# A change to a kernel

A Trainium2 kernel in Tile. Each change is traced through the code before it is run; then its result is given, and at the end why.

## The inputs

From the reference program:

~~~python
kernel_name = 'mk_adaln_d2_jaxref_r4_f5d11f'
~~~

The reference program's inputs, by name, type and shape:

~~~text
L0_attn_x: float32 [8, 512, 256]
L0_attn_norm_w: float32 [256]
L0_attn_Wq: float32 [256, 256]
L0_attn_Wk: float32 [256, 256]
L0_attn_Wv: float32 [256, 256]
L0_attn_Wqf: float32 [16, 16]
L0_attn_Wkf: float32 [16, 16]
L0_attn_Wout: float32 [512, 256]
L0_ffn_W_r: float32 [256, 256]
L0_ffn_W_k: float32 [256, 256]
L0_ffn_W_v: float32 [256, 256]
L0_ffn_mu_r: float32 [256]
L0_ffn_mu_k: float32 [256]
L0_c: float32 [8, 256]
L0_wmod: float32 [256, 1536]
L1_attn_w_qkv: float32 [256, 768]
L1_attn_w_proj: float32 [256, 256]
L1_attn_b_proj: float32 [256]
L1_ffn_w1_w: float32 [1024, 256]
L1_ffn_w1_s: float32 [1024]
L1_ffn_w2_w: float32 [1024, 256]
L1_ffn_w2_s: float32 [1024]
L1_ffn_h1_w: float32 [1024, 1024]
L1_ffn_h1_s: float32 [1024]
L1_ffn_h2_w: float32 [1024, 1024]
L1_ffn_h2_s: float32 [1024]
L1_ffn_w3_w: float32 [256, 1024]
L1_ffn_w3_s: float32 [256]
L1_c: float32 [8, 256]
L1_wmod: float32 [256, 1536]
~~~

## The kernel

This version passes the check below. Parts that the changes do not touch are left out, as marked.

~~~python
from contextlib import ExitStack
import concourse.bass as bass
import concourse.tile as tile
from concourse import mybir
from concourse.masks import make_identity
from concourse._compat import with_exitstack
FP = mybir.dt.float32
BF = mybir.dt.bfloat16
FR = mybir.dt.float32r
I32 = mybir.dt.int32
AF = mybir.ActivationFunctionType
ALU = mybir.AluOpType
AX = mybir.AxisListType
PSUM = bass.MemoryType.PSUM
P = 128
B, T, D = 8, 512, 256
H, HD = 16, 16
NTB = T // P
NC = D // P
# ... lines 20 to 23 left out
BIG = 3.0e38
PAD = (24, 32)
def bcast(ap, shape, axis):
    return ap.unsqueeze(axis).to_broadcast(list(shape))
@with_exitstack
def adaln_two_layers_kernel(ctx: ExitStack, tc: tile.TileContext, t, out):
    nc = tc.nc
    const = ctx.enter_context(tc.tile_pool(name="const", bufs=1))
    def load(pool, name, shape, src, eng=None):
# ... lines 33 to 46 stand in the diff
    nc.vector.memset(eps5, 1e-5)
    eps6 = const.tile([P, 1], FP, name="eps6", tag="eps6")
    nc.vector.memset(eps6, 1e-6)
    one = const.tile([P, 1], FP, name="one", tag="one")
    nc.vector.memset(one, 1.0)
    half = const.tile([P, 2], FP, name="half", tag="half")
    nc.vector.memset(half, 0.0)
# ... lines 54 to 109 stand in the diff
        mv = pool.tile([P, NTB, 2], FP, name="mv", tag="mv", bufs=2)
        sd = pool.tile([P, NTB], FP, name="sd", tag="sd", bufs=2)
        rstd = pool.tile([P, NTB], FP, name="rstd", tag="rstd", bufs=2)
        xn = pool.tile([P, NTB, D], FP, name="xn", tag="xn", bufs=bufs)
        for j in range(NTB):
            nc.vector.bn_stats(st[:, j, :], x[:, j, :])
            nc.vector.bn_aggr(mv[:, j, :], st[:, j, :])
        nc.scalar.activation(sd, mv[:, :, 1], AF.Sqrt, bias=eps5)
        nc.vector.reciprocal(rstd, sd)
        for j in range(NTB):
            nc.vector.tensor_scalar(
                xn[:, j, :], x[:, j, :], mv[:, j, 0:1], rstd[:, j : j + 1], ALU.subtract, ALU.mult
            )
        return xn
    def transposed(psum, src, put):
        for c in range(NC):
            ps = psum.tile([P, T], FP, name="mm", tag="mm")
            for j in range(NTB):
                nc.tensor.transpose(ps[:, j * P : (j + 1) * P], src[:, j, c * P : (c + 1) * P], ident)
            put(c, ps)
    def project(psum, w, col, src):
        ps = psum.tile([P, T], FP, name="mm", tag="mm")
        n = w.shape[1]
        for k in range(n):
            nc.tensor.matmul(
                ps, w[:, k, col : col + P], src[:, k, :T], start=(k == 0), stop=(k == n - 1)
            )
        return ps
    def project_rows(psum, src, w, put, col=0):
        n = w.shape[1]
        for j in range(0, NTB, 2):
            ps = psum.tile([P, 2, D], FP, name="mm", tag="mm")
            for i in range(2):
                for k in range(n):
                    nc.tensor.matmul(
                        ps[:, i, :],
                        src[:, k, (j + i) * P : (j + i + 1) * P],
                        w[:, k, col : col + D],
# ... lines 148 to 151 left out
    def mod_rows(pool, b, first, n, bufs=2):
        bc = pool.tile([P, n, D], FP, name="bc", tag="bc", bufs=bufs)
        nc.sync.dma_start(out=bc, in_=mod_dram[b, first : first + n, :].partition_broadcast(P))
        return bc
    def split(parts, src, rest=None):
        nc.vector.tensor_copy(parts[0], src)
        (rest or nc.vector).tensor_tensor(parts[1], src, parts[0].bitcast(FP), ALU.subtract)
    with ExitStack() as lctx:
        wp = lctx.enter_context(tc.tile_pool(name="w0", bufs=1))
        tok = lctx.enter_context(tc.tile_pool(name="tok0", bufs=1))
        fm = lctx.enter_context(tc.tile_pool(name="fm0", bufs=1))
        atp = lctx.enter_context(tc.tile_pool(name="at0", bufs=2))
        sc = lctx.enter_context(tc.tile_pool(name="sc0", bufs=3, space=PSUM))
        mm = lctx.enter_context(tc.tile_pool(name="mm0", bufs=2, space=PSUM))
        only0 = ExitStack()
# ... lines 167 to 172 stand in the diff
            nc.sync.dma_start(out=w, in_=t[name].rearrange("(k p) n -> p k n", p=P))
# ... lines 174 to 194 stand in the diff
            first, later = wmask[h0 : h0 + 64, 0, :], wmask[h0 : h0 + 64, 1, :]
            nc.gpsimd.affine_select(
                out=first, in_=first, pattern=[[-1, P]], compare_op=ALU.is_ge, fill=-1e30, base=0, channel_multiplier=1
            )
            nc.gpsimd.affine_select(
                out=later, in_=later, pattern=[[-1, P]], compare_op=ALU.is_ge, fill=-1e30, base=WIN, channel_multiplier=1
            )
            nc.gpsimd.affine_select(
                out=later, in_=later, pattern=[[1, P]], compare_op=ALU.is_ge, fill=-1e30, base=0, channel_multiplier=-1
            )
        hot = wp.tile([P, 2], FP, name="hot", tag="hot")
        for e in range(2):
            nc.vector.tensor_reduce(hot[:, e : e + 1], ident[:, 16 * (1 - e) :: 32], AX.X, ALU.add)
        hot2 = wp.tile([P, 2], FP, name="hot2", tag="hot2")
        nc.vector.tensor_scalar(hot2, hot, 2.0, None, ALU.mult)
        maxima = wp.tile([P, 8, P + 16], FP, name="maxima", tag="maxima")
# ... lines 211 to 217 stand in the diff
        def when(time, what):
            plan.append((min(time, END0) + STEP0 * max(time - END0, 0.0), len(plan), what))
# ... lines 220 to 226 stand in the diff
            nc.scalar.activation(held["r"], held["r"], AF.Exp, scale=-0.5)
        def better(held, var, add):
            r, v = held["r"], tok.tile([P, NTB], FP, name="rt", tag="rt", bufs=2)
            nc.vector.scalar_tensor_tensor(v, var, add, r, ALU.add, ALU.mult)
            nc.vector.tensor_tensor(v, v, r, ALU.mult)
            nc.vector.tensor_scalar(v, v, -0.5, 1.5, ALU.mult, ALU.add)
            nc.vector.tensor_tensor(r, r, v, ALU.mult)
        def normed(when, x, first, at_root, last, name, by_act=True):
            held = {}
            def stats(j):
                if j == 0:
                    held["st"] = tok.tile([P, NTB, 6], FP, name="st", tag="st", bufs=2)
                    held["mv"] = tok.tile([P, NTB, 2], FP, name="mv", tag="mv", bufs=2)
                nc.vector.bn_stats(held["st"][:, j, :], x()[:, j, :])
                nc.vector.bn_aggr(held["mv"][:, j, :], held["st"][:, j, :])
            def spread():
                better(held, held["mv"][:, :, 1], 1e-5)
                off = held["off"] = tok.tile([P, NTB], FP, name="off", tag="off", bufs=2)
                nc.vector.scalar_tensor_tensor(off, held["mv"][:, :, 0], -1.0, held["r"], ALU.mult, ALU.mult)
            def norm(j):
                if j == 0:
                    held["x"] = tok.tile([P, NTB, D], FP, name=name, tag=name)
                dst, src = held["x"][:, j, :], x()[:, j, :]
                r, off = held["r"][:, j : j + 1], held["off"][:, j : j + 1]
                if by_act:
                    nc.scalar.activation(dst, src, AF.Identity, bias=off, scale=r)
                else:
                    nc.vector.tensor_scalar(dst, src, r, off, ALU.mult, ALU.add)
            for j in range(NTB):
                when(first[j], lambda j=j: stats(j))
                when(last[j], lambda j=j: norm(j))
            when(at_root, lambda: root(held, held["mv"][:, :, 1], eps5))
            when(at_root + 0.25, spread)
            return held
        def prepare(b):
# ... lines 262 to 267 stand in the diff
            when(t0 - 24.5, fetch)
            ln = normed(
                when,
                lambda: xs0[b],
                [t0 - 21.3 + 0.3 * j for j in range(NTB)],
# ... lines 273 to 283 stand in the diff
                else:
                    nc.gpsimd.tensor_tensor(x, x, h, ALU.add)
            for i, at in enumerate((-16.5, -15.8, -11.9, -11.2)):
                when(t0 + at, lambda i=i: modulated(i))
            rms = {}
            def squares(j):
                if j == 0:
                    rms["ss"] = tok.tile([P, NTB], FP, name="ss", tag="ss", bufs=2)
                junk = tok.tile([P, T], BF, name="junk", tag="junk", bufs=2)[:, :D]
                nc.vector.tensor_tensor_reduce(
                    junk, ln["x"][:, j, :], ln["x"][:, j, :], 1.0 / D, 0.0, ALU.mult, ALU.add, rms["ss"][:, j : j + 1]
# ... lines 295 to 300 stand in the diff
            when(t0 - 13.7, lambda: root(rms, rms["ss"], eps6))
            when(t0 - 13.4, lambda: better(rms, rms["ss"], 1e-6))
            when(t0 - 12.6, scaled)
            def by_features(c):
                ps = held["hT", c] = mm.tile([P, T], FP, name="mm", tag="mm")
                for j in range(NTB):
                    nc.tensor.transpose(ps[:, j * P : (j + 1) * P], held["hr"][:, j, c * P : (c + 1) * P], ident)
            def kept_features(c):
                if c == 0:
                    hTs[b] = fm.tile([P, NC, T], FP, name="hT", tag="hT")
                nc.scalar.copy(hTs[b][:, c, :], held.pop(("hT", c)))
# ... lines 312 to 314 left out
            def projected(c, which):
                if which == "m":
                    ps = mm.tile([P, T], FP, name="mm", tag="mm")
                    nc.tensor.matmul(ps, wqk, held["q", c], start=True, stop=True)
                else:
                    ps = project(mm, wq if which == "q" else wk, c * P, hTs[b])
                held[which, c, "ps"] = ps
            def whole(c):
                held["q", c] = tok.tile([P, T], FP, name="qf", tag="flat", bufs=2)
                nc.vector.tensor_copy(held["q", c], held["q", c, "ps"])
            def apart(c, which, e):
                if e == 0:
                    ready[b, c, which] = fm.tile(
# ... lines 328 to 333 stand in the diff
                    AF.Identity,
                    bias=0.0 if bias is None else bias[:, e : e + 1],
                    scale=half[:, e : e + 1],
                )
            for c, which, at, *then in (
                (0, "q", -7.5, -4.5, -4.1), (0, "k", -6.5, -6.0, -5.75), (0, "m", -3.3, -3.05, -2.8),
                (1, "q", 4.85, 5.95, 7.4), (1, "k", 5.85, 6.2, 6.45), (1, "m", 7.5, 7.8, 8.1),
            ):
                when(t0 + at, lambda c=c, which=which: projected(c, which))
                if which == "q":
                    when(t0 + at + 0.5, lambda c=c: whole(c))
                for e in range(2):
                    when(t0 + then[e], lambda c=c, which=which, e=e: apart(c, which, e))
            def values_of(j):
                ps = held["v", j] = mm.tile([P, 2, D], FP, name="mm", tag="mm")
                for i in range(2):
                    for k in range(NC):
                        nc.tensor.matmul(
                            ps[:, i, :],
                            hTs[b][:, k, (j + i) * P : (j + i + 1) * P],
                            wv[:, k, :],
                            start=(k == 0),
                            stop=(k == NC - 1),
                        )
            def kept_values(j, e):
                vo, vs = vones[b % 2], vswap[b % 2]
                if e is None:
                    nc.scalar.copy(
                        vo[:, j : j + 2, :, 0:HD], held["v", j].rearrange("p j (h d) -> p j h d", d=HD)
                    )
                else:
# ... lines 365 to 371 stand in the diff
        def lin_scores(m, e, bank, p, ps):
            k, qm = ready[m // 2, m % 2, "k"], ready[m // 2, m % 2, "m"]
            o, mats = 0, []
            for kb in ((0,), (1,), (2, 3))[bank]:
                n = T - kb * P
                for i in range(2):
                    r = slice(64 * p + 32 * i, 64 * p + 32 * i + 32)
                    mats.append(
# ... lines 380 to 385 left out
            def post():
                at = ats[m, e, bank, p] = atp.tile(
# ... lines 388 to 390 left out
                for o0 in ((0,), (0,), (0, 256))[bank]:
                    d = at[:, :, o0 : o0 + P]
                    nc.gpsimd.affine_select(
                        out=d, in_=d, pattern=[[0, 2], [1, P]], compare_op=ALU.is_ge, fill=0.0,
# ... lines 395 to 397 left out
        def win_scores(m, h, p, ps):
            q, k = ready[m // 2, m % 2, "q"], ready[m // 2, m % 2, "k"]
            mats, posts = [], []
            for ii in range(4):
                for i in range(2):
                    for e in range(2):
# ... lines 404 to 406 left out
                        mats.append(
# ... lines 408 to 413 left out
                for i in range(2):
                    def post(i=i, ii=ii, blk=4 * h + ii):
                        junk = tok.tile([P, T], BF, name="junk", tag="junk", bufs=2)[:, :P]
                        col = 64 * p + 32 * i + 16
                        nc.vector.tensor_tensor_reduce(
                            junk, ps[:, i, ii * P : (ii + 1) * P], wmask[:, int(blk > 0), :], -1.0, BIG,
                            ALU.add, ALU.min, maxima[:, blk, col : col + 1],
                        )
                    posts.append(post)
            return mats, posts
        def shifted(m, e):
            b, c = m // 2, m % 2
            ps = sums["A", e] = mm.tile([P, T], FP, name="mm", tag="mm")
            here = slice(64 * e, 64 * e + 64)
            for i in range(8):
                nc.tensor.transpose(
                    ps[:, 64 * i : 64 * i + 64], maxima[here, i, 16 * e : 16 * e + P], ident[here, here]
                )
        def kept_shifted(m, e):
            qs = ready[m, "qs", e] = fm.tile([P, T], FP, name="qs", tag="qs", bufs=2)
            nc.vector.tensor_tensor(qs, sums["A", e], ready[m // 2, m % 2, "q"][:, e, :], ALU.add)
        def win_weights(m, h, p, ps):
            k = ready[m // 2, m % 2, "k"]
            mats = []
            for jj in range(4):
                j = 4 * h + jj
                n = min(P, T - 64 * j)
                for i in range(2):
                    for e in range(2):
                        r = slice(64 * p + 32 * i, 64 * p + 32 * i + 32)
                        mats.append(
                            lambda i=i, e=e, jj=jj, j=j, n=n, r=r: nc.tensor.matmul(
                                ps[64 * e : 64 * e + 64, i, jj * P : jj * P + n],
                                k[r, e, 64 * j : 64 * j + 64], ready[m, "qs", e][r, 64 * j : 64 * j + n],
# ... lines 448 to 450 left out
            def post():
                at = aws[m, h, p] = rp.tile([P, 2, T], FP, name="aw", tag="aw", bufs=4)
                n = T if h == 0 else T - 64
                nc.scalar.activation(at[:, :, :n], ps[:, :, :n], AF.Exp, scale=0.25)
                for e in range(2):
                    d = at[64 * e : 64 * e + 64].rearrange("p i (j q) -> p (i j) q", q=P)
                    cuts = [(d[:, :, :64], 1)]
                    if h == 0:
                        cuts.append((d[:, :, 64:], -1))
                    else:
                        cuts += [(d[:, 4 * i : 4 * i + 3, 64:], -1) for i in range(2)]
                    for d, sign in cuts:
                        nc.gpsimd.affine_select(
                            out=d, in_=d, pattern=[[0, d.shape[1]], [sign, 64]], compare_op=ALU.is_ge, fill=0.0,
# ... lines 465 to 468 left out
        def step(s):
            m, i = divmod(s, 10)
            todo = []
            if i in (0, 2, 4, 5, 7, 9):
                if m < 2 * B:
                    e, bank = divmod((0, 2, 4, 5, 7, 9).index(i), 3)
                    for p in range(2):
                        todo.append(lin_scores(m, e, bank, p, sc.tile([P, 2, T], FP, name="sc", tag="sc")))
            else:
                h, p = divmod((1, 3, 6, 8).index(i), 2)
                if m > 0:
                    todo.append(win_weights(m - 1, h, 1 - p, sc.tile([P, 2, T], FP, name="sc", tag="sc")))
                if m < 2 * B:
                    todo.append(win_scores(m, h, p, sc.tile([P, 2, T], FP, name="sc", tag="sc")))
            n = max([len(x) for x, _ in todo], default=0)
            w = 4 if n == 16 else 2
            for a in range(0, n, w):
                for mats, _ in todo:
                    for f in mats[a : a + w]:
                        f()
            posts = [f for _, posts in todo for f in posts]
# ... lines 490 to 493 left out
        def lin_values(m, e):
            b, c = divmod(m, 2)
            sums[m, e] = mm.tile([P, T], FP, name="mm", tag="mm")
            for kb in range(NTB):
                bank, o = ((0, 0), (1, 0), (2, 0), (2, 256))[kb]
                for g in range(NG):
                    nc.tensor.matmul(
                        sums[m, e][32 * g : 32 * g + 32, kb * P : T],
                        vones[b % 2][:, kb, c * 8 + 2 * g + e, :],
                        ats[m, e, bank, g // 2][:, g % 2, o : o + T - kb * P],
# ... lines 504 to 506 left out
        def win_values(m):
            b, c = divmod(m, 2)
            for e in range(2):
                sums[m, 2 + e] = mm.tile([P, T], FP, name="mm", tag="mm")
            for j in range(8):
                w = min(P, T - 64 * j)
                for e in range(2):
                    here = slice(64 * e, 64 * e + 64)
                    for g in range(NG):
                        v = (
                            vones[b % 2][here, j // 2, c * 8 + 2 * g + e, :]
                            if j % 2 == e
                            else vswap[b % 2][here, j // 2, c * 4 + g, :]
                        )
                        nc.tensor.matmul(
                            sums[m, 2 + e][32 * g : 32 * g + 32, 64 * j : 64 * j + w],
                            v,
                            aws[m, j // 4, g // 2][here, g % 2, (j % 4) * P : (j % 4) * P + w],
# ... lines 525 to 528 left out
        def kept_sums(m, i):
            ys = tok.tile([P, T], FP, name="ys", tag="ys", bufs=3)
            nc.scalar.copy(ys, sums[m, i])
            sums[m, i] = ys
        def by_tokens(m, i):
            ps = mm.tile([P, NTB, NG, 32], FP, name="mm", tag="mm")
            for j in range(NTB):
                nc.tensor.transpose(ps[:, j].rearrange("p g d -> p (g d)"), sums[m, i][:, j * P : (j + 1) * P], ident)
            sums[m, i] = ps
        def normalized(m, i):
            b, c = divmod(m, 2)
            e, n = i % 2, 2 * (i // 2) + c
            if e == 0:
                rows[b, n] = tok.tile([P, NTB, P], FP, name="rows", tag="rows", bufs=2)
            ps = sums.pop((m, i))
            rz = tok.tile([P, NTB, NG], FP, name="rz", tag="rz", bufs=2)
            if i < 2:
                nc.vector.tensor_scalar(rz, ps[:, :, :, HD], 1e-6, None, ALU.add)
# ... lines 547 to 549 left out
            nc.vector.tensor_tensor(
                rows[b, n].rearrange("p j (g e d) -> p j g e d", e=2, d=HD)[:, :, :, e, :],
                ps[:, :, :, 0:HD],
                bcast(rz, [P, NTB, NG, HD], 3),
                ALU.mult,
            )
        def finish(b):
            t0 = 20 * b
            held = {}
            def scaled_weights(i):
                bc = rp.tile([P, 1, D], FP, name="br", tag="br")
                nc.sync.dma_start(out=bc, in_=mod_dram[b, 2 + i : 3 + i, :].partition_broadcast(P))
                w, n = ((wout, 4), (wfv, 2))[i]
                held["w", i] = rp.tile([P, n, D], FP, name=f"ws{i}", tag=("xr", "ws1")[i])
                nc.gpsimd.tensor_tensor(held["w", i], w, bcast(bc[:, 0, :], [P, n, D], 1), ALU.mult)
            when(t0 + 26.0, lambda: scaled_weights(0))
            when(t0 + 41.2, lambda: scaled_weights(1))
            def features(c):
                ps = held["c", c] = mm.tile([P, T], FP, name="mm", tag="mm")
                for j in range(NTB):
                    nc.tensor.transpose(ps[:, j * P : (j + 1) * P], rows[b, c][:, j, :], ident)
            def kept_features(c):
                held["cat", c] = (rp if c else fm).tile([P, T], FP, name=f"cat{c}", tag=f"cat{c}", bufs=1 if c else 2)
                nc.scalar.copy(held["cat", c], held.pop(("c", c)))
            for c, at in enumerate((13.95, 23.95, 24.4, 34.4)):
                when(t0 + at, lambda c=c: features(c))
                when(t0 + at + 0.15, lambda c=c: kept_features(c))
            def token_product(key, w, n, src, j, i):
                if i == 0:
                    held[key] = mm.tile([P, 2, D], FP, name="mm", tag="mm")
                for k in range(n):
                    nc.tensor.matmul(
                        held[key][:, i, :],
                        src(k)[:, (j + i) * P : (j + i + 1) * P],
# ... lines 584 to 587 left out
            def added(j):
                x = xs0[b]
                nc.vector.tensor_tensor(x[:, j : j + 2, :], x[:, j : j + 2, :], held.pop("o"), ALU.add)
# ... lines 591 to 594 left out
            ln = normed(
                when,
                lambda: xs0[b],
                [t0 + i for i in (35.6, 35.8, 36.28, 36.29)],
                t0 + (36.5 if b < B - 1 else 37.0),
                [t0 + (37.4 if b < B - 1 else 37.6) + 0.15 * j for j in range(NTB)],
                "hr",
                b == B - 1,
            )
            def by_features(c):
                ps = held["hT", c] = mm.tile([P, T], FP, name="mm", tag="mm")
                for j in range(NTB):
                    nc.tensor.transpose(ps[:, j * P : (j + 1) * P], ln["x"][:, j, c * P : (c + 1) * P], ident)
            def modulated(c):
                if c == 0:
                    held["h"] = rp.tile([P, NC, T + 1], FP, name="hf", tag="hf")
                    nc.vector.memset(held["h"][:, :, 0:1], 0.0)
                nc.scalar.activation(
# ... lines 613 to 615 left out
                    bias=modf[:, 0, c, b : b + 1],
                    scale=modf[:, 1, c, b : b + 1],
# ... lines 618 to 621 left out
            def mixed(i, c):
                h = held["h"]
                if i == 0:
                    held["df"] = rp.tile([P, NC, T], FP, name="df", tag="df")
                    nc.gpsimd.tensor_tensor(held["df"], h[:, :, 1:], h[:, :, :T], ALU.subtract)
                    return
                name, mu = (None, ("xk", muk), ("xr", mur))[i]
                if c == 0:
                    held[name] = rp.tile([P, NC, T], FP, name=name, tag=name)
                nc.vector.scalar_tensor_tensor(
                    held[name][:, c, :], held["df"][:, c, :], mu[:, c : c + 1], h[:, c, :T], ALU.mult, ALU.add
# ... lines 633 to 636 left out
            def keys(c):
                held["k", c] = project(mm, wfk, c * P, held["xk"])
            def squared(c):
                if c == 0:
                    held["ka"] = rp.tile([P, NC, T], FP, name="ka", tag="df")
                ps = held.pop(("k", c))
                if b < B - 1:
                    relu = tok.tile([P, T], FP, name="relu", tag="rot")
                else:
                    relu = rp.tile([P, 2, T], FP, name="relu", tag="aw", bufs=4)[:, 0, :]
                nc.scalar.activation(relu, ps, AF.Relu)
                nc.vector.tensor_tensor(held["ka"][:, c, :], ps, relu, ALU.mult)
# ... lines 649 to 651 left out
            def gate(j):
                if j == 0:
                    held["rg"] = rp.tile([P, NTB, D], FP, name="rg", tag="xk")
                nc.scalar.activation(held["rg"][:, j : j + 2, :], held.pop("r"), AF.Exp, scale=-1.0)
            def gate_of(i):
                if i == 0:
                    nc.scalar.activation(held["rg"], held["rg"], AF.Ln, bias=one)
# ... lines 659 to 662 left out
            for j, at in ((0, 44.5), (2, 45.4)):
                for i in range(2):
                    when(t0 + at + 0.2 * i, lambda j=j, i=i: token_product("r", wr, NC, lambda k: held["xr"][:, k, :], j, i))
                when(t0 + at + 0.45, lambda j=j: gate(j))
            def out_of(j, i):
                x = xs0[b]
                if i == 0:
                    r = held["rg"][:, j : j + 2, :]
                    nc.vector.tensor_tensor(r, r, held.pop("o"), ALU.mult)
                else:
                    nc.gpsimd.tensor_tensor(
                        x[:, j : j + 2, :], x[:, j : j + 2, :], held["rg"][:, j : j + 2, :], ALU.add
# ... lines 675 to 682 left out
        for s in range(20 * B + 9):
# ... lines 684 to 686 left out
        for m in range(2 * B):
            t0 = 10 * m
            when(t0 + 9.45, lambda m=m: shifted(m, 0))
            when(t0 + 9.5, lambda m=m: shifted(m, 1))
            for e in range(2):
                when(t0 + 6.45 + 5 * e, lambda m=m, e=e: lin_values(m, e))
                when(t0 + 6.8 + 5 * e, lambda m=m, e=e: kept_sums(m, e))
                when(t0 + 7.4 + 5 * e, lambda m=m, e=e: by_tokens(m, e))
                when(t0 + 7.7 + 5 * e, lambda m=m, e=e: normalized(m, e))
                when(t0 + 9.75 + 0.1 * e, lambda m=m, e=e: kept_shifted(m, e))
                when(t0 + 20.95 + 0.1 * e, lambda m=m, e=e: kept_sums(m, 2 + e))
# ... lines 698 to 703 stand in the diff
        got1 = {}
        def bring(i):
            if i == 0:
                got1["wqkv"] = wp.tile([P, NC, 3 * D], FP, name="wqkv", tag="wqkv")
                nc.sync.dma_start(out=got1["wqkv"], in_=t["L1_attn_w_qkv"].rearrange("(k p) n -> p k n", p=P))
            elif i == 1:
                got1["rope"] = fm.tile([P, 2, T], FP, name="rope", tag="qm", bufs=2)
                nc.sync.dma_start(out=got1["rope"][:, 0, :], in_=t["rope_cos"])
                nc.sync.dma_start(out=got1["rope"][:, 1, :], in_=t["rope_sin"])
            elif i == 2:
# ... lines 714 to 716 left out
                nc.gpsimd.affine_select(
                    out=diag, in_=diag, pattern=[[-1, P]], compare_op=ALU.is_ge, fill=-4e9, base=0, channel_multiplier=1
                )
            elif i == 3:
                home = [rp.tile([P, 2, T], FP, name="home", tag="aw", bufs=4) for _ in range(2)]
                got1["wproj"], wps[0] = (home[0][:, i, :].rearrange("p (k n) -> p k n", k=NC) for i in range(2))
                got1["bproj"], got1["bc"] = (home[1][:, 0, i * D : (i + 1) * D] for i in range(2))
                nc.sync.dma_start(out=got1["wproj"], in_=w_proj)
                nc.sync.dma_start(out=got1["bproj"], in_=t["L1_attn_b_proj"].partition_broadcast(P))
                nc.sync.dma_start(out=got1["bc"], in_=mod_dram[0, 4, :].partition_broadcast(P))
            else:
                only0.close()
                fpool = got1["ffn"] = ctx.enter_context(tc.tile_pool(name="ffn_w", bufs=1, side="right"))
                lp = got1["lp"] = only1.enter_context(tc.tile_pool(name="only1", bufs=1, side="right"))
                got1["wproj"] = load(lp, "wproj", [P, NC, D], w_proj)
                got1["bproj"] = load(lp, "bproj", [P, D], t["L1_attn_b_proj"].partition_broadcast(P))
# ... lines 733 to 736 left out
                for name in ("w1_s_cols", "w2_s_cols", "h1_s_cols", "h2_s_cols"):
                    full[name] = load(fpool, name, [P, NF], t[name])
                full["w3_s"] = load(fpool, "w3_s", [P, D], t["L1_ffn_w3_s"].partition_broadcast(P))
# ... lines 740 to 743 left out
        only1, full = ExitStack(), {}
        for i, at in enumerate((146.2, 150.0, 157.0, 171.5)):
            when(at, lambda i=i: bring(i))
        when1(48.2, lambda: bring(4))
        for i, name in enumerate(("w1T", "w2T")):
# ... lines 749 to 757 left out
        def look(m):
            raw = looks[m] = got1["lp"].tile([P, 1024], FP, name="raw", tag="raw")
            nc.sync.dma_start(out=raw.rearrange("p (k n) -> p k n", k=raws[m].shape[1]), in_=raws[m])
# ... lines 761 to 767 left out
        def looked():
            worst = got1["lp"].tile([P, 1], FP, name="worst", tag="worst")
            nc.vector.tensor_reduce(worst, full["low"], AX.X, ALU.max)
            ps = mm.tile([P, T], FP, name="mm", tag="mm")
# ... lines 772 to 775 left out
        def prepare1(b):
            t0 = 24 * b
            def fetch():
                xs1[b] = tok.tile([P, NTB, D], FP, name="x", tag="x", bufs=4)
# ... lines 780 to 786 left out
            in_time(begin, fetch)
            ln = normed(
# ... lines 789 to 796 left out
            def fold(i):
                if i == 0:
                    held["bc"] = mod_rows(got1["lp"], b, 4, 1, 2)[:, 0, :] if b else got1["bc"]
                    if b:
                        wps[b] = got1["ffn"].tile([P, NC, D], FP, name="wps", tag="wps", bufs=2)
                elif i == 1:
                    bc = held["bc"]
                    nc.gpsimd.tensor_tensor(wps[b], got1["wproj"], bcast(bc, [P, NC, D], 1), ALU.mult)
                    nc.gpsimd.tensor_tensor(bc, bc, got1["bproj"], ALU.mult)
                else:
                    h = xs1[b][:, 2 * i - 4 : 2 * i - 2, :]
                    nc.gpsimd.tensor_tensor(h, h, bcast(held["bc"], [P, 2, D], 1), ALU.add)
# ... lines 809 to 813 left out
            def by_features(c):
                ps = mm.tile([P, T], FP, name="mm", tag="mm")
                for j in range(NTB):
                    nc.tensor.transpose(ps[:, j * P : (j + 1) * P], ln["x"][:, j, c * P : (c + 1) * P], ident)
                held["hT", c] = ps
            def modulated(c):
                if c == 0:
                    home = (fm, "qm", 2) if b == 1 else ((fm, "hT", 1), (tok, "hr", 1))[b % 2]
                    hT1[b] = home[0].tile([P, NC, T], FP, name="hT", tag=home[1], bufs=home[2])
                nc.scalar.activation(
# ... lines 824 to 826 left out
                    bias=modf[:, 2, c, b : b + 1],
                    scale=modf[:, 3, c, b : b + 1],
                )
            for c, at in enumerate(((148.38, 149.4), (168.65, 168.95), (t0 - 24.55, t0 - 18.55))[min(b, 2)]):
                in_time(at, lambda c=c: by_features(c))
                in_time(at + (0.12, 0.45, 0.2, 0.45)[min(b, 3)], lambda c=c: modulated(c))
            def rotation(c, which, in_time, at, then, turn, last):
                got = {}
                def projected(k):
                    if k == 0:
                        got["ps"] = mm.tile([P, T], FP, name="mm", tag="mm")
                    col = (D if which == "k" else 0) + c * P
                    nc.tensor.matmul(
                        got["ps"], got1["wqkv"][:, k, col : col + P], hT1[b][:, k, :], start=(k == 0), stop=(k == NC - 1)
                    )
                def copied():
                    got["flat"] = tok.tile([P, T], FP, name="flat", tag="flat", bufs=2)
                    nc.scalar.copy(got["flat"], got["ps"])
                def swapped():
                    got["rot"] = tok.tile([P, T], FP, name="rot", tag="rot")
                    nc.vector.stream_shuffle(got["rot"], got["flat"], swap)
                def rotated(i):
                    flat, rot = got["flat"], got["rot"]
                    dst, m1, op = ((rot, got1["rope"][:, 1, :], ALU.mult), (flat, got1["rope"][:, 0, :], ALU.mult), (flat, rot, ALU.add))[i]
                    nc.gpsimd.tensor_tensor(dst, dst, m1, op)
                def apart(e):
                    if e == 0:
                        ready1[b, c, which] = fm.tile(
                            [P, 2, T], FP, name=which, tag="q" + which, bufs=3 if which == "k" else 2
                        )
                    nc.scalar.activation(
                        ready1[b, c, which][:, e, :],
                        got["flat"],
                        AF.Identity,
                        bias=hot[:, e : e + 1] if which == "k" else 0.0,
                        scale=half[:, e : e + 1],
# ... lines 863 to 871 left out
            for c, which, at, begin, then, turn, last in (
# ... lines 873 to 876 left out
            ):
                if b == 0:
                    rotation(c, which, when, (begin, begin), then, turn, last)
                else:
# ... lines 881 to 883 left out
                    rotation(c, which, when1, (at, at + (0.05 if near else 1)), at + (0.5 if near else 1.6), turn, (at + 5.3, at + 6.1))
            def values_of(j, i):
                if i == 0:
                    held["v"] = mm.tile([P, 2, D], FP, name="mm", tag="mm")
# ... lines 888 to 895 left out
            def kept_values(j):
                ps = held.pop("v")
                nc.scalar.copy(vones[b % 2][:, j : j + 2, :, 0:HD], ps.rearrange("p j (h d) -> p j h d", d=HD))
# ... lines 899 to 904 left out
        def scores(n, step):
# ... lines 906 to 908 left out
            ps = sc.tile([P, 2, T], FP, name="sc", tag="sc")
            o, mats, posts = 0, [], []
            for qb in ((3,), (2,), (1, 0))[bank]:
                m = (qb + 1) * P
                for i, g in enumerate(gs):
# ... lines 914 to 922 left out
                    def post(i=i, g=g, qb=qb, m=m, o=o):
                        col = 32 * g + 16
                        junk = tok.tile([P, T], BF, name="junk", tag="junk", bufs=2)
                        nc.vector.tensor_tensor_reduce(
# ... lines 927 to 931 left out
                            ALU.add,
                            ALU.min,
                            maxima[:, NTB * e + qb, col : col + 1],
# ... lines 935 to 942 left out
            ps = mm.tile([P, T], FP, name="mm", tag="mm")
# ... lines 944 to 952 left out
        def weights(n, step):
# ... lines 954 to 957 left out
            ps = sc.tile([P, 2, T], FP, name="sc", tag="sc")
# ... lines 959 to 988 left out
            yss[n] = mm.tile([P, T], FP, name="mm", tag="mm")
# ... lines 990 to 1004 left out
            ps = mm.tile([P, NTB, NG, 32], FP, name="mm", tag="mm")
# ... lines 1006 to 1011 left out
                rows1[b, c] = tok.tile([P, NTB, P], FP, name="rows", tag="rows", bufs=2)
# ... lines 1013 to 1097 left out
        t0 = 24 * B
# ... lines 1099 to 1111 left out
        def modulated8(c):
            if c == 0:
                held8["h"] = fm.tile([P, NC, T], FP, name="hT", tag="hT")
            nc.scalar.activation(
# ... lines 1116 to 1118 left out
                bias=modf[:, 4, c, 0:1],
# ... lines 1120 to 1128 left out
            ps = held8[f] = sc.tile([P, 2, T], FP, name="sc", tag="sc")
# ... lines 1130 to 1151 left out
        for f, at in enumerate((200.0, 200.6, 203.7, 209.6, 211.0, 214.0, 215.0, 216.0)):
# ... lines 1153 to 1159 left out
    def feed_forward(exact):
        with ExitStack() as fctx:
# ... lines 1162 to 1166 left out
            tok = fctx.enter_context(tc.tile_pool(name=f"tok2{exact}", bufs=2 if exact else 1))
            if exact:
                tok.tile([P, PAD[1]], FP, name="pad1", tag="pad1", bufs=1)
            hp = fctx.enter_context(tc.tile_pool(name=f"hw{exact}", bufs=1 if exact else 3))
            mm = fctx.enter_context(tc.tile_pool(name=f"mm2{exact}", bufs=8, space=PSUM))
            if exact:
                h1 = hp.tile([P, NF, DH], FR, name="h1", tag="h1")
                for dst, name in ((h1, "h1T"), (h2, "h2T")):
                    src = t[name].rearrange("(k p) n -> p k n", p=P)
# ... lines 1176 to 1195 left out
            def times(name, n, col, parts):
                ps = mm.tile([P, T], FP, name="mm", tag="mm")
                if exact:
                    w, col = full[name], col
                else:
# ... lines 1201 to 1204 left out
                    col = 0
# ... lines 1206 to 1228 left out
            for b in range(B):
# ... lines 1230 to 1232 left out
                bc = mod_rows(tok, b, 5, 1, 2 if exact else 1)
# ... lines 1234 to 1258 left out
                    ps = mm.tile([P, 2, D], FP, name="mm", tag="mm")
# ... lines 1260 to 1340 left out
~~~

## The check

Each version is built for the chip and then run in the instruction-level simulator with its race detector on. The run must end, and the outputs must be finite and agree with the reference within bounds. A version can fail by a data race, a semaphore race, a deadlock, NaN or inf, wrong values, a read of memory that it has not written, or a refusal by the build. The simulator fills memory that was never written with NaN and refuses most reads of bytes that still belong to an earlier tile. Tile gives a tile its slot at its first write; tiles of one tag take their slots in the order in which the code first writes them, while other ready work may be reordered; a deadlock over slots is found when the kernel is built. The race detector takes semaphore waits and drains, with what follows from them, as order. Queue order serves between TensorE's matmuls and transposes, except in the row-tile case below; on another engine it does not order a compute instruction's write after an earlier compute instruction's read, whatever the distance. It also counts as data races, when nothing orders them, two engines on one PSUM bank and 32-partition quadrant, reads included; two matmuls from different row tiles of one tiling mode into one bank and quadrant; and two Pool instructions in which different Q7 cores both read or both write the same 16 partitions, the cores being counted from each operand's start partition. A wait on an engine's compute instruction covers its earlier compute instructions. Most reads of SBUF or PSUM bytes last written under another tensor's name are refused, padding included.

## Change 1, to the kernel above

~~~diff
--- before.py
+++ after.py
@@ -33,14 +33,6 @@
         dst = pool.tile(list(shape), FP, name=name, tag=name)
         (eng or nc.sync).dma_start(out=dst, in_=src)
         return dst
-    ini = ExitStack()
-    ipool = ini.enter_context(tc.tile_pool(name="ini", bufs=1, side="right"))
-    c_sb, wm_sb = [], []
-    for layer in range(2):
-        c_sb.append(load(ipool, f"c{layer}", [P, NC, B], t[f"L{layer}_cT"].rearrange("(k p) b -> p k b", p=P)))
-        wm_sb.append(
-            load(ipool, f"wm{layer}", [P, NC, 6 * D], t[f"L{layer}_wmod"].rearrange("(k p) n -> p k n", p=P))
-        )
     ident = const.tile([P, P], FP, name="ident", tag="ident")
     make_identity(nc, ident)
     eps5 = const.tile([P, 1], FP, name="eps5", tag="eps5")
@@ -54,56 +46,9 @@
     for g in range(NG):
         nc.vector.memset(half[32 * g : 32 * g + 16, 0:1], 1.0)
     nc.vector.tensor_scalar(half[:, 1:2], half[:, 0:1], -1.0, 1.0, ALU.mult, ALU.add)
-    mod = ipool.tile([B, 6, D], FP, name="mod", tag="mod")
     dram = ctx.enter_context(tc.tile_pool(name="dram", bufs=1, space=bass.MemoryType.DRAM))
     mod_dram = dram.tile([B, 6, D], FP, name="mod_dram", tag="mod_dram")
     modf = const.tile([P, 6, NC, B], FP, name="modf", tag="modf")
-    with tc.tile_pool(name="ps_ini", bufs=4, space=PSUM) as psi:
-        def clamp(dst, src):
-            neg = ipool.tile([B, D], FP, name="neg", tag="neg", bufs=2)
-            sgn = ipool.tile([B, D], FP, name="sgn", tag="sgn", bufs=2)
-            val = ipool.tile([B, D], FP, name="val", tag="val", bufs=2)
-            nc.vector.tensor_copy(val, src)
-            nc.vector.tensor_scalar(neg, val, -1.0, 0.25, ALU.mult, ALU.max)
-            nc.vector.tensor_tensor(neg, neg, val, ALU.max)
-            nc.vector.tensor_scalar(sgn, val, 0.0, 2.0, ALU.is_ge, ALU.mult)
-            nc.vector.scalar_tensor_tensor(dst, sgn, -1.0, neg, ALU.add, ALU.mult)
-        sT = []
-        for layer in range(2):
-            s = ipool.tile([P, NC, B], FP, name=f"s{layer}", tag=f"s{layer}")
-            nc.scalar.activation(s, c_sb[layer], AF.Silu)
-            sT.append(s)
-        def rows(layer, v):
-            ps = psi.tile([P, 512], FP, name="psi", tag="psi")
-            for k in range(NC):
-                nc.tensor.matmul(
-                    ps[:B, :D],
-                    sT[layer][:, k, :],
-                    wm_sb[layer][:, k, v * D : (v + 1) * D],
-                    start=(k == 0),
-                    stop=(k == NC - 1),
-                )
-            return ps[:B, :D]
-        nc.vector.tensor_scalar_add(mod[:, 0, :], rows(0, 1), 1.0)
-        nc.vector.tensor_copy(mod[:, 1, :], rows(0, 0))
-        for i, (layer, v) in enumerate(((0, 2), (0, 5), (1, 2), (1, 5))):
-            clamp(mod[:, 2 + i, :], rows(layer, v))
-        psf = psi.tile([P, 512], FP, name="psf", tag="psf", bufs=1)
-        psf = psf[:, : 6 * NC * B].rearrange("p (v c b) -> p v c b", v=6, c=NC)
-        for i, (layer, v) in enumerate(((0, 3), (0, 4), (1, 0), (1, 1), (1, 3), (1, 4))):
-            for c in range(NC):
-                for k in range(NC):
-                    nc.tensor.matmul(
-                        psf[:, i, c, :],
-                        wm_sb[layer][:, k, v * D + c * P : v * D + (c + 1) * P],
-                        sT[layer][:, k, :],
-                        start=(k == 0),
-                        stop=(k == NC - 1),
-                    )
-        for i in range(6):
-            nc.vector.tensor_scalar_add(modf[:, i], psf[:, i], float(i % 2))
-        nc.sync.dma_start(out=mod_dram, in_=mod)
-    ini.close()
     x_mid = dram.tile([B, T, D], FP, name="x_mid", tag="x_mid")
     def layernorm(pool, x, bufs=2):
         st = pool.tile([P, NTB, 6], FP, name="st", tag="st", bufs=2)
@@ -167,6 +112,20 @@
         rp = only0.enter_context(tc.tile_pool(name="only0", bufs=1, side="right"))
         def weight(name, n=NC, cols=D):
             return load(rp, name, [P, n, cols], t[name].rearrange("(k p) n -> p k n", p=P))
+        xs0, sT, wm = {}, [], []
+        cs = [load(const, f"c{i}", [P, NC, B], t[f"L{i}_cT"].rearrange("(k p) b -> p k b", p=P)) for i in range(2)]
+        xs0[0] = tok.tile([P, NTB, D], FP, name="x", tag="x", bufs=4)
+        nc.sync.dma_start(out=xs0[0], in_=t["L0_attn_x"][0].rearrange("(j p) d -> p j d", p=P))
+        for layer in range(2):
+            home = (lambda: atp.tile([P, 2, T], FP, name="wm", tag="at0", bufs=4)) if layer == 0 else (
+                lambda: rp.tile([P, 2, T], FP, name="wm", tag="aw", bufs=4)
+            )
+            wm.append([home() for _ in range(3)])
+        def load_wm(layer):
+            for i, w in enumerate(wm[layer]):
+                src = t[f"L{layer}_wmod"].rearrange("(k p) n -> p k n", p=P)
+                nc.sync.dma_start(out=w, in_=src[:, :, i * T : (i + 1) * T])
+        load_wm(0)
         wqkv0 = wp.tile([P, NC, 3 * D], FP, name="wqkv", tag="wqkv")
         wq, wk, wv = (wqkv0[:, :, i * D : (i + 1) * D] for i in range(3))
         for w, name in ((wq, "L0_attn_Wq"), (wk, "L0_attn_Wk"), (wv, "L0_attn_Wv")):
@@ -174,21 +133,87 @@
         wqf = load(rp, "wqf", [P, P], t["Wqf_blocks"])
         wkf = load(rp, "wkf", [P, P], t["Wkf_blocks"])
         normw = load(rp, "normw", [P, NC], t["norm_w_cols"])
+        load_wm(1)
         wout = weight("L0_attn_Wout", 4)
         wr, wfk, wfv = weight("W_rT"), weight("W_kT"), weight("W_vT")
         mur = load(rp, "mur", [P, NC], t["mu_r_cols"])
         muk = load(rp, "muk", [P, NC], t["mu_k_cols"])
-        for w in (wq, wk, wv):
-            for k in range(NC):
-                nc.gpsimd.tensor_scalar(w[:, k, :], w[:, k, :], normw[:, k : k + 1], None, ALU.mult)
         wqk = wp.tile([P, P], FP, name="wqk", tag="wqk")
         wT = [rp.tile([P, P], FP, name=f"wT{i}", tag=f"wT{i}") for i in range(2)]
-        ps = mm.tile([P, T], FP, name="mm", tag="mm")
-        for i, w in enumerate((wqf, wkf)):
-            nc.tensor.transpose(ps[:, i * P : (i + 1) * P], w, ident)
-            nc.vector.tensor_copy(wT[i], ps[:, i * P : (i + 1) * P])
-        nc.tensor.matmul(ps[:, 2 * P : 3 * P], wT[0], wT[1], start=True, stop=True)
-        nc.vector.tensor_copy(wqk, ps[:, 2 * P : 3 * P])
+        def folded(i):
+            if i == 0:
+                ps = got0["wqk"] = mm.tile([P, T], FP, name="mm", tag="mm")
+                for j, w in enumerate((wqf, wkf)):
+                    nc.tensor.transpose(ps[:, j * P : (j + 1) * P], w, ident)
+                return
+            ps = got0["wqk"]
+            if i == 1:
+                for j in range(2):
+                    nc.vector.tensor_copy(wT[j], ps[:, j * P : (j + 1) * P])
+                nc.tensor.matmul(ps[:, 2 * P : 3 * P], wT[0], wT[1], start=True, stop=True)
+            else:
+                nc.vector.tensor_copy(wqk, ps[:, 2 * P : 3 * P])
+        got0 = {}
+        for layer in range(2):
+            silu = const.tile([P, NC, B], FP, name=f"s{layer}", tag=f"s{layer}")
+            nc.scalar.activation(silu, cs[layer], AF.Silu)
+            sT.append(silu)
+        s_all = rp.tile([P, NC, T], FP, name="sall", tag="xr")[:, :, :P]
+        nc.scalar.activation(s_all, bcast(cs[0][:, :, 0], [P, NC, P], 2), AF.Silu)
+        mod_a = rp.tile([P, 2, T], FP, name="mod", tag="aw", bufs=4)[:B].rearrange("p i (j d) -> p (i j) d", d=D)
+        mod_b = rp.tile([P, NC, T], FP, name="mod", tag="df")[:B, 0, :]
+        clamps = rp.tile([P, NC, T], FP, name="clamps", tag="xk")
+        def clamp(dst, src):
+            p, n = src.shape
+            neg, sgn = clamps[:p, 0, :n], clamps[:p, 1, :n]
+            nc.vector.tensor_scalar(neg, src, -1.0, 0.25, ALU.mult, ALU.max)
+            nc.vector.tensor_tensor(neg, neg, src, ALU.max)
+            nc.vector.tensor_scalar(sgn, src, 0.0, 2.0, ALU.is_ge, ALU.mult)
+            nc.vector.scalar_tensor_tensor(dst, sgn, -1.0, neg, ALU.add, ALU.mult)
+        def mod_product(ps, weights, layer, col, n):
+            w, o = wm[layer][col // T], col % T
+            for k in range(NC):
+                nc.tensor.matmul(ps, weights[:, k, :], w[:, k, o : o + n], start=(k == 0), stop=(k == NC - 1))
+        def on_every_row():
+            ps = got0["bc"] = sc.tile([P, 2, T], FP, name="sc", tag="sc")
+            for o, v in ((D, 1), (0, 0)):
+                mod_product(ps[:, 0, o : o + D], s_all, 0, v * D, D)
+            mod_product(ps[:, 1, :D], s_all, 0, 2 * D, D)
+        def by_batches(layer):
+            if layer == 0:
+                ps = got0["rows"] = sc.tile([P, 2, T], FP, name="sc", tag="sc")
+                mod_product(ps[:B, 0, :], sT[0], 0, 0, T)
+                ps = ps[:B, 1, :]
+            else:
+                ps = got0["rows"] = mm.tile([P, T], FP, name="mm", tag="mm")
+                ps = ps[:B]
+            for i, v in enumerate((2, 5)):
+                mod_product(ps[:, i * D : (i + 1) * D], sT[layer], layer, v * D, D)
+        def kept_batches(layer, i=1):
+            ps = got0["rows"]
+            if i == 0:
+                nc.vector.tensor_scalar_add(mod_a[:, 0, :], ps[:B, 0, D:], 1.0)
+                nc.vector.tensor_copy(mod_a[:, 1, :], ps[:B, 0, :D])
+            elif layer == 0:
+                clamp(mod_a[:, 2:4, :].rearrange("p v d -> p (v d)"), ps[:B, 1, :])
+                nc.sync.dma_start(out=mod_dram[:, 0:4, :], in_=mod_a)
+            else:
+                clamp(mod_b, ps[:B])
+                nc.sync.dma_start(out=mod_dram[:, 4:6, :], in_=mod_b.rearrange("p (v d) -> p v d", d=D))
+        def mod_features(i):
+            if i == 0:
+                got0["f"] = sc.tile([P, 2, T], FP, name="sc", tag="sc")
+            psf = got0["f"][:, 0, : 6 * NC * B].rearrange("p (v c b) -> p v c b", v=6, c=NC)
+            layer, v = ((0, 3), (0, 4), (1, 0), (1, 1), (1, 3), (1, 4))[i]
+            for c in range(NC):
+                w, o = wm[layer][v // 2], v % 2 * D + c * P
+                for k in range(NC):
+                    nc.tensor.matmul(
+                        psf[:, i, c, :], w[:, k, o : o + P], sT[layer][:, k, :], start=(k == 0), stop=(k == NC - 1)
+                    )
+            if i == 5:
+                for i in range(6):
+                    nc.vector.tensor_scalar_add(modf[:, i], psf[:, i], float(i % 2))
         wmask = rp.tile([P, 2, P], FP, name="wmask", tag="wmask")
         nc.gpsimd.memset(wmask, 0.0)
         for h0 in (0, 64):
@@ -211,7 +236,11 @@
         nc.gpsimd.memset(maxima, 0.0)
         vones = [wp.tile([P, NTB, H, 32], FP, name=f"vo{i}", tag=f"vo{i}") for i in range(2)]
         vswap = [rp.tile([P, NTB, H // 2, 32], FP, name=f"vs{i}", tag=f"vs{i}") for i in range(2)]
-        for v in vones + vswap:
+        nc.gpsimd.memset(vones[0], 1.0)
+        for w in (wq, wk, wv):
+            for k in range(NC):
+                nc.gpsimd.tensor_scalar(w[:, k, :], w[:, k, :], normw[:, k : k + 1], None, ALU.mult)
+        for v in (vswap[0], vones[1], vswap[1]):
             nc.gpsimd.memset(v, 1.0)
         plan = []
         END0, END1, STEP0, STEP1 = 20 * B + 9.0, 9.0, 0.8, 0.603
@@ -220,7 +249,7 @@
         def when1(time, what):
             slow = min(max(time, 0.0), END1)
             plan.append((20 * B + 0.6 + slow + STEP1 * (time - slow), len(plan), what))
-        xs0, hTs, ready, ats, aws, sums, rows = {}, {}, {}, {}, {}, {}, {}
+        hTs, ready, ats, aws, sums, rows = {}, {}, {}, {}, {}, {}
         def root(held, var, add):
             held["r"] = tok.tile([P, NTB], FP, name="rr", tag="rr", bufs=4)
             nc.scalar.activation(held["r"], var, AF.Ln, bias=add)
@@ -262,6 +291,9 @@
             t0 = 20 * b
             held = {}
             def fetch():
+                if b == 0:
+                    got0["ga"] = held["bc"] = rp.tile([P, 3, D], FP, name="bc", tag="bc")
+                    return
                 xs0[b] = tok.tile([P, NTB, D], FP, name="x", tag="x", bufs=4)
                 nc.sync.dma_start(out=xs0[b], in_=t["L0_attn_x"][b].rearrange("(j p) d -> p j d", p=P))
                 held["bc"] = mod_rows(rp, b, 0, 3, 1)
@@ -273,11 +305,18 @@
                 t0 - 20.25,
                 [t0 - 17.85 + 0.4 * j for j in range(NTB)],
                 "h",
+                b > 0,
             )
             row = lambda i: bcast(held["bc"][:, i, :], [P, NTB, D], 1)
             def modulated(i):
                 h, x = ln["x"], xs0[b]
-                if i < 2:
+                if b == 0 and i < 2:
+                    m = bcast(got0["bc"][:, 0, D - i * D : 2 * D - i * D], [P, NTB, D], 1)
+                    if i == 0:
+                        nc.vector.scalar_tensor_tensor(h, m, 1.0, h, ALU.add, ALU.mult)
+                    else:
+                        nc.vector.tensor_tensor(h, h, m, ALU.add)
+                elif i < 2:
                     nc.gpsimd.tensor_tensor(h, h, row(i), (ALU.mult, ALU.add)[i])
                 elif i == 2:
                     nc.gpsimd.tensor_tensor(h, h, row(2), ALU.mult)
@@ -295,6 +334,12 @@
                 )
             def scaled():
                 held["hr"] = tok.tile([P, NTB, D], FP, name="hr", tag="hr")
+                if b == 0:
+                    for j in range(NTB):
+                        nc.vector.tensor_scalar(
+                            held["hr"][:, j, :], ln["x"][:, j, :], rms["r"][:, j : j + 1], None, ALU.mult
+                        )
+                    return
                 nc.gpsimd.tensor_tensor(held["hr"], ln["x"], bcast(rms["r"], [P, NTB, D], 2), ALU.mult)
             for j in range(NTB):
                 when(t0 - 14.4 + 0.15 * j, lambda j=j: squares(j))
@@ -328,6 +373,11 @@
                         [P, 2, T], FP, name="q" + which, tag="q" + which, bufs=3 if which == "k" else 2
                     )
                 bias = {"q": None, "k": hot, "m": hot2}[which]
+                if b == 0 and c == 0 and which == "m":
+                    nc.vector.tensor_scalar(
+                        ready[b, c, which][:, e, :], held["m", c, "ps"], half[:, e : e + 1], bias[:, e : e + 1], ALU.mult, ALU.add
+                    )
+                    return
                 nc.scalar.activation(
                     ready[b, c, which][:, e, :],
                     held["q", c] if which == "q" else held[which, c, "ps"],
@@ -365,7 +415,7 @@
                     here, there = slice(64 * e, 64 * e + 64), slice(64 - 64 * e, 128 - 64 * e)
                     src = vo[there, j : j + 2].rearrange("p j (q e) d -> p j q e d", e=2)
                     nc.vector.tensor_copy(vs[here, j : j + 2, :, 0:HD], src[:, :, :, e, 0:HD])
-            for j, at in ((0, -2.3), (2, -1.5)):
+            for j, at in ((0, -2.3), (2, -1.5)) if b else ((0, 0.4), (2, 1.4)):
                 when(t0 + at, lambda j=j: values_of(j))
                 for e, then in ((None, at + 0.5), (0, 4.3 + 0.1 * j), (1, 4.7 + 0.1 * j)):
                     when(t0 + then, lambda j=j, e=e: kept_values(j, e))
@@ -698,6 +748,17 @@
                 when(t0 + (22.95, 23.4)[e], lambda m=m, e=e: by_tokens(m, 2 + e))
                 when(t0 + (23.15, 23.6)[e], lambda m=m, e=e: normalized(m, 2 + e))
             when(t0 + 20.45, lambda m=m: win_values(m))
+        when(-22.0, on_every_row)
+        when(-21.9, lambda: by_batches(0))
+        for i, at in enumerate((-14.2, -13.65, -12.1)):
+            when(at, lambda i=i: folded(i))
+        when(-12.0, lambda: kept_batches(0, 0))
+        when(-2.75, lambda: kept_batches(0))
+        for i, at in enumerate((-21.8, -21.7, -10.3, -6.4, -2.7, -2.6)):
+            when(at, lambda i=i: mod_features(i))
+        when(-11.95, lambda: clamp(got0["ga"][:, 2, :], got0["bc"][:, 1, :D]))
+        when(2.4, lambda: by_batches(1))
+        when(2.6, lambda: kept_batches(1))
         for b in range(B):
             prepare(b)
             finish(b)
~~~

### Trace

1. Hunks in order.
   - Hunk 1 drops the pool `ini` with `c_sb`, `wm_sb`.
   - Hunk 2 drops `mod`, the `ps_ini` PSUM block, all modulation products, and the one `dma_start(out=mod_dram, in_=mod)`.
   - Hunk 3 adds `cs`, an early `xs0[0]`, `wm` (three `at0` tiles, three `aw` tiles) and `load_wm(0)`.
   - Hunk 4 adds `load_wm(1)`, `folded`, `s_all` (tag xr), `mod_a` (aw), `mod_b` (df), `clamps` (xk), and the product functions over `sc` and `mm`.
   - Hunk 5 moves the `normw` folding after `memset(vones[0])`.
   - Hunk 6 drops `xs0` from the dictionary line.
   - Hunk 7 gives batch 0 its own `fetch`.
   - Hunk 8 has batch 0 modulate from PSUM on VectorE; hunk 9 scales on VectorE.
   - Hunk 10 puts one `apart` on VectorE; hunk 11 moves batch 0's `values_of` to 0.4 and 1.4.
   - Hunk 12 schedules the new functions with `when`.

2. Weight slices. `load_wm` writes `src[:, :, i*T:(i+1)*T]`, [128, 2, 512], into each tile; 3 x 512 = 1536 = 6D. `mod_product` takes `wm[layer][col // T]`, `o = col % T`: v=0 gives tile 0, o 0; v=2 gives tile 1, o 0; v=5 gives col 1280, tile 2, o 256. `mod_features` with v=3 gives tile 1, o = 256 + 128c, and with v=4 gives tile 2, o = 128c. Every slice stays inside 512 columns. The indices agree with the removed code.

3. PSUM of `on_every_row`. Bank 0 of an `sc` tile gets v=1 at columns 256..511, two matmuls, then v=0 at 0..255. The second group's start clears the whole bank's bits. Does that lose the first group? The Trainium skill's PSUM page states that only bits are cleared and data stays; the first group is complete, so nothing adds afterwards. `modulated(0)` reads `[D:2D]`, the scale, as (m + 1)*h, and `modulated(1)` reads `[0:D]`, the shift. Each VectorE instruction has one PSUM input. Closed.

4. `sc` slots: three tiles, two banks each. `got0["bc"]` is taken at -22.0, `rows` at -21.9, `f` at -21.8. Last reads: `bc` at -11.95, `rows` at -2.75, `f` at -2.6 (trip i=5, which writes `modf`). Step 0 takes two new `sc` tiles, and all three are done by -2.6, so no slot cycle follows here. `folded` holds one `mm` tile from -14.2 to -12.1. `values_of` takes `mm` at 0.4 and 1.4, read at 0.9 and 1.9; `by_batches(1)` takes one at 2.4, read at 2.6. The next printed `mm` request is 4.85. Two slots suffice.

5. Borrowed SBUF tags. `aw` has four slots: three `wm` tiles of layer 1 plus `mod_a`. `wm[1]` is last read by `by_batches(1)` at 2.4, and `mod_a` by the DMA of -2.75. The first `aw` of `win_weights` comes with m=1, i=1, step 11. `s_all` (xr) is read at -22.0, before `scaled_weights(0)` at 26.0; `mod_b` (df) is sent out at 2.6, before `mixed`. These close.

6. `clamps` and `ga`. For batch 0 `fetch` only creates the tile; the write is `clamp(got0["ga"][:, 2, :], ...)` at -11.95. `modulated(2)` at t0-11.9 reads `row(2)` alone. Rows 0 and 1 are never read for b=0, because the first branch catches i<2. The neg and sgn halves are written before they are read. Closed by `-11.95 < -11.9` and the branch.

7. `mod_a` is complete before it is sent: `kept_batches(0, 0)` fills rows 0 and 1 at -12.0, `kept_batches(0)` fills 2:4 and then issues `dma_start(out=mod_dram[:, 0:4, :], in_=mod_a)`, all at -2.75. That is the only write of `mod_dram` rows 0..3; rows 4..5 come at 2.6.

8. Who reads `mod_dram`, and when? Removing the prologue removed a write that stood ahead of every reader. `finish` reads row 2 at t0+26.0, after -2.75. `bring(3)` reads row 4 at 157. `fetch` for b>=1 runs `mod_rows(rp, b, 0, 3, 1)`, whose source is `mod_dram[b, 0:3, :]`, under `when(t0 - 24.5, fetch)`.
   - b=0: time -24.5, the new branch returns, no read.
   - b=1: t0 = 20, time 20 - 24.5 = -4.5.
   - b=4: t0 = 80, time 55.5.
   - b=7: time 115.5.

9. Does b=1's read come after the write? `when` stores `min(time, END0) + STEP0 * max(time - END0, 0)`, and for negative times that is the time itself. The plan holds -4.5 for the read and -2.75 for the write. The code that drains the plan is left out; the key is (time, count), and the whole kernel's order depends on times, as `folded` at -14.2 being registered after `fetch` closures shows no other order. So the read is emitted 1.75 units ahead of the write.

10. Could dependency tracking mend that? Tile draws edges from the order of emission. A read emitted first gets no edge from a later write; the later write instead waits for the read. So the DMA of b=1's `bc` takes row 1 of `mod_dram` with no earlier writer at all: `mod_dram` is a DRAM pool tile whose first write is the -2.75 DMA, so at -4.5 nothing has written it. Could `bc`'s single slot delay the read past the write? Its previous holder is done at about -11.9, and a delay would not change the recorded direction. The suspicion stands: the tile is read before it is first written.

11. Remaining places. `xs0[0]` is written early, before `stats` at -21.3. `apart` on VectorE computes ps*half + hot2, the same affine form. `scaled` per j uses a [128, 1] scalar at the same partition. `vones[0]` is set to ones before `kept_values` at 0.9. `vswap` copies at 4.4 and later precede `win_values` at 20.45. No further fault appears.

12. Weighing. Products, slots and clamps close. The one finding is certain by the printed times: batch 1's `fetch` at -4.5 reads `mod_dram` before the -2.75 write gives it contents. The forecast is a failure by a read of unwritten memory; NaN in batch 1 would be the later sign of the same thing.

Verdict before the run: it reads memory that it has not written, or goes out of bounds (chance of passing: 5 in 100).

### Result

The version produced NaN or inf.

~~~text
NonfiniteError: mod_dram_78 has 98304 nan elements, 100%
~~~

## Trying a fix

Steps 8 to 10 found it: 98304 is 128 x 3 x 256, batch 1's broadcast of `mod_dram[1, 0:3, :]` at -4.5, all unwritten. `when(-2.75, lambda: kept_batches(0))` set it off; the store must be emitted before -4.5, since moving one reader would delay its prefetch.

~~~diff
--- before.py
+++ after.py
@@ -754,5 +754,5 @@
             when(at, lambda i=i: folded(i))
         when(-12.0, lambda: kept_batches(0, 0))
-        when(-2.75, lambda: kept_batches(0))
+        when(-4.6, lambda: kept_batches(0))
         for i, at in enumerate((-21.8, -21.7, -10.3, -6.4, -2.7, -2.6)):
             when(at, lambda i=i: mod_features(i))
~~~

At -4.6 the clamp and the store of rows 0 to 3 are emitted before the fetch at -4.5, so the fetch waits for them. Their inputs exist since -21.9 and -12.0, and `clamps` was last used at -11.95. The PSUM slot is merely released earlier, and no tile is added. The remaining risk is a second fault in left-out lines that the NaN stop hid. Chance of passing: 86 in 100.

The patched version passed the check.

The pass confirms that a store emitted at -4.6, ahead of the fetch at -4.5, ends the NaN; the patched version was not run on a chip. The patch cures the fault and keeps every part of the change, giving up only the later time of the clamp and store. The cause's "must be emitted before -4.5" is too strong: by the printed times, batch 1's fetch could instead be set after -2.75.

## Why change 1 failed

The deciding rule is that dependencies follow the order in which the code emits instructions, so the later write cannot order an earlier read; the check's text adds that memory never written holds NaN.

In the kernel before the change, `nc.sync.dma_start(out=mod_dram, in_=mod)` in the prologue protected the same fetch line.

A chip would be harmed too: by the code, the read takes whatever DRAM held (not run).

The trace in hindsight. The cause was reached; the outcome class was not, since NaN was reported. Steps 8 to 10 decided it.

Step 12 is false in "NaN in batch 1 would be the later sign": the message reports NaN on the `mod_dram` read itself.

Step 8 is false in "`bring(3)` reads row 4 at 157": the list of times gives 157.0 to `bring(2)` and 171.5 to `bring(3)`, which is still after the write of row 4 at 2.6.

Step 9 is false in "`folded` at -14.2 being registered after `fetch` closures": its `when` calls precede `for b in range(B): prepare(b)`. Step 9 also leaned on the unprinted draining code; the results support time order.

Step 11 is false in "`vswap` copies at 4.4 and later": the first is at 4.3, still before 20.45.

Step 10's doubt about the single `bc` slot is settled: it did not delay the read past the write. The patched version's pass agrees with the closures of steps 2 to 7.

To carry over. When a prologue that fills a tile, in DRAM or on the chip, is broken into scheduled pieces, compute the emission time of every read of that tile, prefetches for later iterations included, and compare it with the write's time. Match an element count in the message to the shape of the access, broadcast included.
